# A change to a kernel

A Trainium2 kernel in Tile for eight cores. Each change is traced through the code before it is run; then its result is given, and at the end why.

## The inputs

From the reference program:

~~~python
kernel_name = 'mk_conv_seq_d1_conv_nchw512_2362bf'
_drawn_inputs = setup_float32
def setup_float32(seed: int = 0):
    np.random.seed(seed)
    _w = jnp.asarray
    def _rec_inputs():
        import jax
        import jax.numpy as jnp
        _gk = jax.random.key(0)
        x = 7.22e-05 + 1 * jax.random.normal(jax.random.fold_in(_gk, 1), (16, 512, 32, 32), jnp.float32)
        return x
    x = _rec_inputs()
    def _L0_conv_setup():
        import jax, jax.numpy as jnp
        import numpy as np
        N_HEADS = 8
        N_GROUPS = 32
        EPS = 1e-05
        key = jax.random.key(0)
        ks = jax.random.split(key, 3)
        B, C, H, W = (16, 512, 32, 32)
        x = jax.random.normal(ks[0], (B, C, H, W), dtype=jnp.float32)
        gn_w = jnp.ones((C,), dtype=jnp.float32)
        gn_b = jnp.zeros((C,), dtype=jnp.float32)
        qkv_w = jax.random.normal(ks[1], (3 * C, C), dtype=jnp.float32) * (1.0 / np.sqrt(C))
        qkv_b = jnp.zeros((3 * C,), dtype=jnp.float32)
        proj_w = jax.random.normal(ks[2], (C, C), dtype=jnp.float32) * (1.0 / np.sqrt(C))
        proj_b = jnp.zeros((C,), dtype=jnp.float32)
        return {'x': x, 'gn_w': gn_w, 'gn_b': gn_b, 'qkv_w': qkv_w, 'qkv_b': qkv_b, 'proj_w': proj_w, 'proj_b': proj_b}
    _L0_conv_all = _L0_conv_setup()
    _L0_conv_in = {k: v for k, v in _L0_conv_all.items() if k in ('gn_w', 'gn_b', 'qkv_w', 'qkv_b', 'proj_w', 'proj_b', )}
    del _L0_conv_all
    return {
        "x": x,
        "L0_conv_gn_w": _L0_conv_in["gn_w"],
        "L0_conv_gn_b": _L0_conv_in["gn_b"],
        "L0_conv_qkv_w": _L0_conv_in["qkv_w"],
        "L0_conv_qkv_b": _L0_conv_in["qkv_b"],
        "L0_conv_proj_w": _L0_conv_in["proj_w"],
        "L0_conv_proj_b": _L0_conv_in["proj_b"],
    }
def setup_float32(seed=0):
    import zlib
    import numpy as np
    out = dict(_drawn_inputs(seed))
    spreads = {'L0_conv_gn_w': (1.0, 0.6),
     'L0_conv_gn_b': (0.0, 0.1),
     'L0_conv_qkv_b': (0.0, 0.1),
     'L0_conv_proj_b': (0.0, 0.1)}
    factors = {}
    for name, (base, spread) in spreads.items():
        noise = np.random.default_rng([zlib.crc32(name.encode()), seed]).standard_normal(out[name].shape)
        drawn = base * np.exp(spread * noise) if base else spread * noise
        out[name] = jnp.asarray(drawn.astype(out[name].dtype))
    for name, factor in factors.items():
        out[name] = (out[name] * factor).astype(out[name].dtype)
    return out
def setup_inputs():
    return {k: jnp.asarray(v).astype(jnp.bfloat16) for k, v in setup_float32(0).items()}
~~~

## The kernel

This version passes the check below.

~~~python
from concourse import bass, mybir
from concourse.libnrt import PhysicalAddress, logical_to_physical_core_id, get_dma_mask_from_physical
BF = mybir.dt.bfloat16
F32 = mybir.dt.float32
ALU = mybir.AluOpType
ACTF = mybir.ActivationFunctionType
ENG = mybir.EngineType
def input_shard_spec():
    return {"x": (("core_a", "core_b", "hbm"), None, None, None)}
EPS = 1e-5
NB = 2
NQ = 4
TQ = 256
SCALE = 0.125
def kernel(tc, ins, outs):
    nc = tc.nc
    x, out = ins["x"], outs[0]
    xv = x.rearrange("b (k p) h w -> b p k (h w)", p=128)
    outv = out.rearrange("b (k p) h w -> b p k (h w)", p=128)
    outr = out.rearrange("(r b) c h w -> b r c (h w)", b=NB)
    wq_v = ins["L0_conv_qkv_w"].rearrange("(pr par th d) c -> th par d pr c", pr=4, par=2, th=3, d=64)
    wp_v = ins["L0_conv_proj_w"].rearrange("(ob p) c -> p ob c", p=128)
    bq_v = ins["L0_conv_qkv_b"].rearrange("(pr par th d) -> th pr par d", pr=4, par=2, th=3, d=64)
    with (
        tc.sbuf_pool(name="sb", bufs=1) as sb,
        tc.sbuf_pool(name="small", bufs=2) as small,
        tc.sbuf_pool(name="work", bufs=3) as work,
        tc.sbuf_pool(name="pa", bufs=5) as pa_pool,
        tc.sbuf_pool(name="pp", bufs=9) as pp,
        tc.psum_pool(name="ps_s", bufs=3) as ps_s,
        tc.psum_pool(name="ps_av", bufs=1) as ps_av,
        tc.psum_pool(name="ps_bg", bufs=1) as ps_bg,
        tc.tile_pool(name="dram", bufs=1, space=bass.MemoryType.DRAM) as dpool,
        nc.allow_non_contiguous_dma("small bias loads"),
        tc.manual_schedule(engines={ENG.PE, ENG.Activation}),
    ):
        xs = [[sb.tile([128, 1024], BF, name=f"x{b}{k}") for k in range(4)] for b in range(NB)]
        xn = [[sb.tile([128, 1024], BF, name=f"xn{b}{k}") for k in range(4)] for b in range(NB)]
        wraw = [sb.tile([128, 4, 512], BF, name=f"wraw{t}") for t in range(3)]
        wpraw = sb.tile([128, 4, 512], BF, name="wpraw")
        wT = [[sb.tile([128, 4, 128], BF, name=f"wT{t}{p}") for p in range(4)] for t in range(2)]
        wvT = sb.tile([128, 4, 512], BF, name="wvT")
        wpT = sb.tile([128, 4, 512], BF, name="wpT")
        qT = [[[sb.tile([128, 512], BF, name=f"q{b}{p}{h}") for h in range(2)] for p in range(4)] for b in range(NB)]
        kT = [[sb.tile([128, 1024], BF, name=f"k{b}{p}") for p in range(4)] for b in range(NB)]
        vv = [[sb.tile([128, 8, 65], BF, name=f"v{b}{s}") for s in range(8)] for b in range(NB)]
        ys = [[sb.tile([128, 4, TQ], BF, name=f"y{b}{t}") for t in range(NQ)] for b in range(NB)]
        ident = sb.tile([128, 128], BF, name="ident")
        gmat = sb.tile([128, 128], F32, name="gmat")
        gnrow = sb.tile([12, 128], BF, name="gnrow")
        qkvrow = sb.tile([12, 128], BF, name="qkvrow")
        bias = sb.tile([128, 24], F32, name="bias")
        bvb = sb.tile([128, 4], BF, name="bvb")
        pbias = sb.tile([128, 4], F32, name="pbias")
        mhalf = sb.tile([128, 4], F32, name="mhalf")
        scr = sb.tile([128, 1024], BF, name="scr")
        recv = [[dpool.tile([8, 512, TQ], BF, name=f"r{b}{t}") for t in range(NQ)] for b in range(NB)]
        for k in range(4):
            nc.sync.dma_start(out=xs[0][k][:], in_=xv[0][:, k, :])
        for i, nme in enumerate(("L0_conv_gn_w", "L0_conv_gn_b", "L0_conv_proj_b")):
            nc.gpsimd.dma_start(out=gnrow[4 * i:4 * i + 4, :], in_=ins[nme].rearrange("(k p) -> k p", p=128))
        for th in range(3):
            nc.gpsimd.dma_start(out=qkvrow[4 * th:4 * th + 4, :].rearrange("r (par d) -> r par d", par=2), in_=bq_v[th])
        for th in (1, 0, 2):
            for par in range(2):
                nc.sync.dma_start(out=wraw[th][64 * par:64 * par + 64], in_=wq_v[th, par])
        nc.sync.dma_start(out=wpraw[:], in_=wp_v)
        for k in range(4):
            nc.sync.dma_start(out=xs[1][k][:], in_=xv[1][:, k, :])
        nc.vector.memset(gmat[:], 1.0 / 16.0)
        nc.vector.memset(ident[:], 1.0)
        nc.vector.memset(mhalf[:], -0.5)
        nc.gpsimd.affine_select(out=ident[:], in_=ident[:], pattern=[[-1, 128]], compare_op=ALU.is_equal,
                                fill=0.0, base=0, channel_multiplier=1)
        g3 = gmat[:].rearrange("p (g j) -> p g j", j=16)
        nc.gpsimd.affine_select(out=g3, in_=g3, pattern=[[-16, 8], [0, 16]], compare_op=ALU.is_ge,
                                fill=0.0, base=0, channel_multiplier=1)
        nc.gpsimd.affine_select(out=g3, in_=g3, pattern=[[16, 8], [0, 16]], compare_op=ALU.is_ge,
                                fill=0.0, base=15, channel_multiplier=-1)
        nc.scalar.activation(mhalf[0:1, 0:1], mhalf[0:1, 0:1], ACTF.Exp, scale=0.0)
        nc.vector.memset(mhalf[0:1, 0:1], -0.5)
        def ones_cols(b):
            for s in range(8):
                nc.gpsimd.memset(vv[b][s][:, :, 64:65], 1.0)
        def copy(dst, src, b=None, act=False):
            if act:
                if b is None:
                    nc.scalar.copy(dst, src)
                else:
                    nc.scalar.activation(dst, src, ACTF.Identity, bias=b)
            elif b is None:
                nc.vector.tensor_copy(dst, src)
            else:
                nc.vector.tensor_scalar(dst, src, b, None, op0=ALU.add)
        def s_tile():
            return ps_s.tile([128, 1024], F32, name="S")
        def bg_tile():
            return ps_bg.tile([128, 512], F32, name="BG")
        def w_transpose(pt, src):
            for k in range(4):
                nc.tensor.transpose(pt[:, k], src[:, k * 128:(k + 1) * 128], ident[:])
        def w_unit(dst, src, act):
            pt = bg_tile()[:].bitcast(BF)[:, 0:512].rearrange("p (k o) -> p k o", k=4)
            w_transpose(pt, src)
            copy(dst, pt, act=act)
        def bn_block(b, k, mv):
            st = small.tile([128, 2, 6], F32, name="st")
            for h in range(2):
                nc.vector.bn_stats(st[:, h], xs[b][k][:, h * 512:(h + 1) * 512])
            nc.vector.bn_aggr(mv[:, k], st[:])
        def gn_finish(b, mv, nvar, engines):
            msq = small.tile([128, 4], F32, name="msq")
            if nvar:
                nc.vector.tensor_tensor(msq[:, 0:nvar], mv[:, 0:nvar, 0], mv[:, 0:nvar, 0], op=ALU.mult)
                nc.vector.tensor_tensor(mv[:, 0:nvar, 1], mv[:, 0:nvar, 1], msq[:, 0:nvar], op=ALU.add)
            gp = bg_tile()[:, 0:8]
            nc.tensor.matmul(gp, gmat[:], mv[:].rearrange("p n t -> p (n t)"), start=True, stop=True)
            gs = small.tile([128, 4, 2], F32, name="gs")
            nc.vector.tensor_copy(gs[:].rearrange("p n t -> p (n t)"), gp)
            a = small.tile([128, 4], F32, name="a")
            bb = small.tile([128, 4], F32, name="bb")
            nc.vector.tensor_tensor(msq[:], gs[:, :, 0], gs[:, :, 0], op=ALU.mult)
            nc.vector.tensor_tensor(a[:], gs[:, :, 1], msq[:], op=ALU.subtract)
            nc.vector.tensor_scalar(a[:], a[:], 0.0, EPS, op0=ALU.max, op1=ALU.add)
            nc.gpsimd.tensor_tensor(a[:], a[:], mhalf[:], op=ALU.pow)
            nc.vector.tensor_tensor(a[:], a[:], bias[:, 0:4], op=ALU.mult)
            nc.vector.tensor_tensor(bb[:], gs[:, :, 0], a[:], op=ALU.mult)
            nc.vector.tensor_tensor(bb[:], bias[:, 4:8], bb[:], op=ALU.subtract)
            for k in range(4):
                e = engines[k]
                if e == "act":
                    nc.scalar.activation(xn[b][k][:], xs[b][k][:], ACTF.Identity, scale=a[:, k:k + 1],
                                         bias=bb[:, k:k + 1])
                else:
                    e.tensor_scalar(xn[b][k][:], xs[b][k][:], a[:, k:k + 1], bb[:, k:k + 1],
                                    op0=ALU.mult, op1=ALU.add)
        def qk_mm(ps, b, th, p, h):
            for k in range(4):
                nc.tensor.matmul(ps, wT[th][p][:, k], xn[b][k][:, h * 512:(h + 1) * 512],
                                 start=(k == 0), stop=(k == 3))
        def qk_evac(ps, b, th, p, h, act=False):
            dst = kT[b][p][:, h * 512:(h + 1) * 512] if th else qT[b][p][h][:]
            copy(dst, ps, bias[:, 12 + 4 * th + p:13 + 4 * th + p], act)
        def v_mm(ps, b, s):
            for k in range(4):
                nc.tensor.matmul(ps, xn[b][k][:, s * 128:(s + 1) * 128], wvT[:, k, :],
                                 start=(k == 0), stop=(k == 3))
        def v_evac(ps, b, s, act=False):
            copy(vv[b][s][:, :, 0:64], ps.rearrange("p (h d) -> p h d", d=64), act=act)
        def mm(ps, u):
            (v_mm if u[0] == "v" else qk_mm)(ps, *u[1:])
        def ev(ps, u, act=False):
            (v_evac if u[0] == "v" else qk_evac)(ps, *u[1:], act=act)
        def unit(u, act=False):
            ps = bg_tile()[:]
            mm(ps, u)
            ev(ps, u, act)
        def double(u0, u1):
            ps = s_tile()
            mm(ps[:, 0:512], u0)
            mm(ps[:, 512:1024], u1)
            ev(ps[:, 0:512], u0, act=True)
            ev(ps[:, 512:1024], u1)
        def p_major(b, ts):
            return [(b, t, p, j) for p in range(4) for t in ts for j in range(4)]
        def t_major(b, ts):
            return [(b, t, p, j) for t in ts for p in range(4) for j in range(4)]
        slots = p_major(0, (0, 1)) + p_major(0, (2, 3)) + p_major(1, (0, 1)) + t_major(1, (2, 3))
        n = len(slots)
        P, av, A = {}, {}, {}
        def scores(i):
            b, t, p, j = slots[i]
            ps = s_tile()[:].rearrange("p (h s t) -> p h s t", h=2, s=2)
            for s2 in range(2):
                s = 2 * j + s2
                for h in range(2):
                    r = slice(64 * h, 64 * h + 64)
                    nc.tensor.matmul(ps[:, h, s2], kT[b][p][r, s * 128:(s + 1) * 128],
                                     qT[b][p][t // 2][r, (t % 2) * TQ:(t % 2 + 1) * TQ], start=True, stop=True)
            pt = pp.tile([128, 2, 2, TQ], BF, name="P")
            nc.scalar.activation(pt[:], ps, ACTF.Exp, scale=SCALE)
            P[i] = pt
        def attend(i):
            b, t, p, j = slots[i]
            if j == 0:
                av[0] = ps_av.tile([128, 2, 2, 65], F32, name="AV")
            acc, pt = av[0], P.pop(i)
            for s2 in range(2):
                s = 2 * j + s2
                for tt in range(2):
                    for h in range(2):
                        nc.tensor.matmul(acc[:, tt, h], pt[:, h, s2, tt * 128:(tt + 1) * 128],
                                         vv[b][s][:, 2 * p + h], start=(s == 0 and tt == 0 and h == 0),
                                         stop=(s == 7), skip_group_check=True)
            if j == 3:
                if p == 0:
                    A[b, t] = pa_pool.tile([128, 2, 512], BF, name="A")
                raw = work.tile([128, 2, 2, 65], F32, name="raw")
                nc.vector.tensor_copy(raw[:], acc[:])
                rz = small.tile([128, 4], F32, name="rz")
                rz4 = rz[:].rearrange("p (t h) -> p t h", t=2)
                nc.vector.reciprocal(rz4, raw[:, :, :, 64])
                nc.vector.tensor_tensor(
                    A[b, t][:, :, p * 128:(p + 1) * 128].rearrange("p t (h d) -> p t h d", h=2),
                    raw[:, :, :, 0:64], rz4.unsqueeze(3).to_broadcast([128, 2, 2, 64]), op=ALU.mult)
        hT = {}
        def out_transpose(b, t):
            pt = bg_tile()[:].bitcast(BF).rearrange("p (k t) -> p k t", k=4)
            for tt in range(2):
                for p in range(4):
                    nc.tensor.transpose(pt[:, p, tt * 128:(tt + 1) * 128],
                                        A[b, t][:, tt, p * 128:(p + 1) * 128], ident[:])
            h = work.tile([128, 4, TQ], BF, name="hT")
            nc.vector.tensor_copy(h[:], pt)
            hT[b, t] = h
        def out_proj(b, t, half):
            ps = bg_tile()[:].rearrange("p (o t) -> p o t", o=2)
            h = hT[b, t]
            for o2 in range(2):
                ob = 2 * half + o2
                for k in range(4):
                    nc.tensor.matmul(ps[:, o2], wpT[:, k, ob * 128:(ob + 1) * 128], h[:, k],
                                     start=(k == 0), stop=(k == 3))
            for o2 in range(2):
                ob = 2 * half + o2
                nc.vector.scalar_tensor_tensor(ys[b][t][:, ob], ps[:, o2], pbias[:, ob:ob + 1],
                                               xs[b][ob][:, t * TQ:(t + 1) * TQ], op0=ALU.add, op1=ALU.add)
        ones_cols(0)
        mv0 = sb.tile([128, 4, 2], F32, name="mv0")
        for k in range(3):
            bn_block(0, k, mv0)
        nc.scalar.activation(scr[:], xs[0][3][:], ACTF.Identity, scale=1.0 / 1024, accum_out=mv0[:, 3, 0:1])
        nc.scalar.activation(scr[:], xs[0][3][:], ACTF.Square, scale=1.0 / 32, accum_out=mv0[:, 3, 1:2])
        bp = ps_av.tile([128, 2, 2, 65], F32, name="AV")[:].rearrange("p a b c -> p (a b c)").bitcast(BF)
        nc.tensor.transpose(bp[:, 0:12], gnrow[:], ident[0:12, 0:12])
        nc.tensor.transpose(bp[:, 12:24], qkvrow[:], ident[0:12, 0:12])
        nc.scalar.copy(bias[:], bp[:, 0:24])
        nc.scalar.copy(bvb[:], bp[:, 20:24])
        pt = s_tile()[:].bitcast(BF)[:, 0:1024].rearrange("p (a k o) -> p a k o", a=2, k=4)
        for a, th in enumerate((1, 0)):
            w_transpose(pt[:, a], wraw[th][:, 0])
            nc.scalar.copy(wT[th][0][:], pt[:, a])
        gn_finish(0, mv0, 3, [nc.vector, nc.vector, "act", nc.gpsimd])
        for hp in range(2):
            pt = s_tile()[:].bitcast(BF)[:, 0:1024].rearrange("p (a k o) -> p k a o", a=2, k=4)
            for a in range(2):
                w_transpose(pt[:, :, a], wraw[2][:, 2 * hp + a])
            copy(wvT[:, :, hp * 256:(hp + 1) * 256].rearrange("p k (a o) -> p k a o", a=2), pt, act=True)
        double(("k", 0, 1, 0, 0), ("k", 0, 1, 0, 1))
        unit(("q", 0, 0, 0, 0))
        def wt(th, p):
            return lambda: w_unit(wT[th][p][:], wraw[th][:, p], True)
        def wpt(p):
            return lambda: w_unit(wpT[:, :, p * 128:(p + 1) * 128], wpraw[:, p], True)
        def pb_unit():
            pbp = bg_tile()
            for ob in range(4):
                for k in range(4):
                    nc.tensor.matmul(pbp[:, ob:ob + 1], wpT[:, k, ob * 128:(ob + 1) * 128], bvb[:, k:k + 1],
                                     start=(k == 0), stop=(k == 3))
            nc.vector.tensor_tensor(pbias[:], pbp[:, 0:4], bias[:, 8:12], op=ALU.add)
        V = lambda b, s: ("v", b, s)
        K = lambda b, p, h: ("k", b, 1, p, h)
        Q = lambda b, p, h: ("q", b, 0, p, h)
        early = [
            ((0, 1), [], (V(0, 0), V(0, 1)), [wt(1, 1), wt(0, 1)]),
            ((2, 3), [0], (V(0, 2), V(0, 3)), [lambda: unit(V(0, 4))]),
            ((4, 5), [1], (V(0, 5), V(0, 6)), [lambda: unit(V(0, 7)), wt(1, 2)]),
            ((6, 7), [2, 3, 4], (K(0, 1, 0), K(0, 1, 1)), [lambda: unit(Q(0, 1, 0)), wt(0, 2)]),
        ]
        for ss, atts, dbl, fns in early:
            for i in ss:
                scores(i)
            fns[0]()
            double(*dbl)
            for a in atts:
                attend(a)
            for f in fns[1:]:
                f()
        mv1 = sb.tile([128, 4, 2], F32, name="mv1")
        U = []
        def add(d, e, c, f):
            U.append((d, e, c, f))
        for p in (2, 3):
            if p == 3:
                add(8 * p - 4, 0, 0.25, wt(1, p))
                add(8 * p - 4, 0, 0.25, wt(0, p))
            for h in range(2):
                add(8 * p, 0, 1.05, lambda p=p, h=h: unit(K(0, p, h)))
            add(8 * p, 0, 1.05, lambda p=p: unit(Q(0, p, 0)))
        for p in range(4):
            add(26, 0, 0.25, wpt(p))
            add(32 + 8 * p, 0, 1.05, lambda p=p: unit(Q(0, p, 1)))
        add(30, 0, 0.3, pb_unit)
        for s in range(8):
            add(60 + s, 24, 1.05, lambda s=s: unit(V(1, s)))
        for p in range(4):
            for h in range(2):
                add(62 + 8 * p, 24, 1.05, lambda p=p, h=h: unit(K(1, p, h)))
            add(62 + 8 * p, 24, 1.05, lambda p=p: unit(Q(1, p, 0)))
            add(94 + 4 * p, 24, 1.05, lambda p=p: unit(Q(1, p, 1)))
        for (b, t), e, d in (((0, 0), 32, 60), ((0, 1), 36, 68), ((0, 2), 64, 90), ((0, 3), 68, 96),
                             ((1, 0), 96, 110), ((1, 1), 100, 114), ((1, 2), 116, 121)):
            add(d - 2, e, 0.55, lambda b=b, t=t: out_transpose(b, t))
            add(d - 1, e + 1, 1.05, lambda b=b, t=t: out_proj(b, t, 0))
            add(d, e + 2, 1.05, lambda b=b, t=t: out_proj(b, t, 1))
        U.sort(key=lambda u: u[0])
        i, att, credit = 8, 5, 0.0
        gn1 = False
        while i < n:
            burst = list(range(i, min(i + 3, n)))
            for s in burst:
                scores(s)
            i = burst[-1] + 1
            rate, acc = 0.0, 0.0
            for d, e, c, f in U:
                acc += c
                rate = max(rate, acc / max(d - burst[0], 3))
            credit = max(-1.5, min(credit, 1.5)) + rate * len(burst)
            todo = []
            for u in list(U):
                if (credit > 0.3 * u[2] and u[1] <= burst[0]) or u[0] < i + 3:
                    todo.append(u[3])
                    credit -= u[2]
                    U.remove(u)
            if not gn1 and i >= 12:
                gn1 = True
                for k in range(4):
                    bn_block(1, k, mv1)
                todo.insert(0, lambda: gn_finish(1, mv1, 4, [nc.gpsimd] * 4))
                ones_cols(1)
            atts = list(range(att, burst[0]))
            att = burst[0]
            seq = []
            nu, na = len(todo), len(atts)
            for idx, a in enumerate(atts):
                want = (nu * idx + na - 1) // max(na, 1)
                while nu - len(todo) < want and todo:
                    seq.append(todo.pop(0))
                seq.append(lambda a=a: attend(a))
                if slots[a][3] == 3 and todo:
                    seq.append(todo.pop(0))
            seq += todo
            for f in seq:
                f()
        for u in U:
            u[3]()
        for a in range(att, n):
            attend(a)
        b, t = NB - 1, NQ - 1
        hL = work.tile([128, 4, TQ], BF, name="hT")
        yp = [s_tile()[:].rearrange("p (o t) -> p o t", o=4) for _ in range(1)][0]
        def last_t(ps_):
            pt = bg_tile()[:].bitcast(BF).rearrange("p (k t) -> p k t", k=4)
            for tt in range(2):
                for p in ps_:
                    nc.tensor.transpose(pt[:, p, tt * 128:(tt + 1) * 128],
                                        A[b, t][:, tt, p * 128:(p + 1) * 128], ident[:])
            nc.vector.tensor_copy(hL[:, ps_[0]:ps_[-1] + 1], pt[:, ps_[0]:ps_[-1] + 1])
        last_t([0, 1, 2])
        for ob in range(4):
            nc.tensor.matmul(yp[:, ob], ident[:], xs[b][ob][:, t * TQ:(t + 1) * TQ], start=(ob % 2 == 0), stop=False,
                             skip_group_check=True)
            for k in range(3):
                nc.tensor.matmul(yp[:, ob], wpT[:, k, ob * 128:(ob + 1) * 128], hL[:, k], start=False, stop=False,
                                 skip_group_check=True)
        last_t([3])
        for ob in range(4):
            nc.tensor.matmul(yp[:, ob], wpT[:, 3, ob * 128:(ob + 1) * 128], hL[:, 3], start=False, stop=True,
                             skip_group_check=True)
        for ob in range(4):
            copy(ys[b][t][:, ob], yp[:, ob], pbias[:, ob:ob + 1], act=ob % 2 == 0)
        chunks = [(b, t) for b in range(NB) for t in range(NQ)]
        flat = [recv[b][t] for b, t in chunks]
        with tc.collective(replica_groups=[list(range(8))], shared_outs=[r[:] for r in flat], sems=len(chunks)) as cc:
            for arm in tc.SwitchCoreId([ENG.Pool]):
                rank = arm.logical % 8
                base = arm.logical - rank
                t_phys = logical_to_physical_core_id(base, arm.node_id_4)
                pa = PhysicalAddress.from_phys(t_phys, node_id=arm.node_id_4)
                if rank == 0:
                    cc.wait_entry_barrier(synchronizes=[r[:] for r in flat])
                    tot = sum(get_dma_mask_from_physical(
                        logical_to_physical_core_id(base + r, arm.node_id_4), t_phys).bit_count() for r in range(1, 8))
                    for i, (b, t) in enumerate(chunks):
                        nc.gpsimd.dma_start(outv[b, :, :, t * TQ:(t + 1) * TQ], ys[b][t][:])
                        cc.wait_inc(cc.sems[i], tot, acquire=[flat[i][:]])
                        nc.gpsimd.dma_start(outr[b, 1:8, :, t * TQ:(t + 1) * TQ], flat[i][1:8])
                else:
                    for i, (b, t) in enumerate(chunks):
                        cc.remote_dma(flat[i][rank].rearrange("(k p) t -> p k t", p=128), ys[b][t][:],
                                      remote_sem=cc.sems[i], pid=pa.pnc, routing_id=pa.rid,
                                      dma_engine_mask=get_dma_mask_from_physical(int(arm) % 128, t_phys))
~~~

## The check

Each version is built for the chip and then run in the instruction-level simulator with its race detector on. The run must end, and the outputs must be finite and agree with the reference within bounds. A version can fail by a data race, a semaphore race, a deadlock, NaN or inf, wrong values, a read of memory that it has not written, or a refusal by the build. The simulator fills memory that was never written with NaN and refuses most reads of bytes that still belong to an earlier tile. Tile gives a tile its slot at its first write; tiles of one tag take their slots in the order in which the code first writes them, while other ready work may be reordered; a deadlock over slots is found when the kernel is built.

## Change 1, to the kernel above

~~~diff
--- before.py
+++ after.py
@@ -32,7 +32,7 @@
         tc.psum_pool(name="ps_bg", bufs=1) as ps_bg,
         tc.tile_pool(name="dram", bufs=1, space=bass.MemoryType.DRAM) as dpool,
         nc.allow_non_contiguous_dma("small bias loads"),
-        tc.manual_schedule(engines={ENG.PE, ENG.Activation}),
+        tc.manual_schedule(engines={ENG.PE, ENG.Activation, ENG.DVE}),
     ):
         xs = [[sb.tile([128, 1024], BF, name=f"x{b}{k}") for k in range(4)] for b in range(NB)]
         xn = [[sb.tile([128, 1024], BF, name=f"xn{b}{k}") for k in range(4)] for b in range(NB)]
@@ -108,11 +108,10 @@
             for h in range(2):
                 nc.vector.bn_stats(st[:, h], xs[b][k][:, h * 512:(h + 1) * 512])
             nc.vector.bn_aggr(mv[:, k], st[:])
-        def gn_finish(b, mv, nvar, engines):
+            nc.vector.scalar_tensor_tensor(mv[:, k, 1:2], mv[:, k, 0:1], mv[:, k, 0:1], mv[:, k, 1:2],
+                                           op0=ALU.mult, op1=ALU.add)
+        def gn_finish(b, mv, engines):
             msq = small.tile([128, 4], F32, name="msq")
-            if nvar:
-                nc.vector.tensor_tensor(msq[:, 0:nvar], mv[:, 0:nvar, 0], mv[:, 0:nvar, 0], op=ALU.mult)
-                nc.vector.tensor_tensor(mv[:, 0:nvar, 1], mv[:, 0:nvar, 1], msq[:, 0:nvar], op=ALU.add)
             gp = bg_tile()[:, 0:8]
             nc.tensor.matmul(gp, gmat[:], mv[:].rearrange("p n t -> p (n t)"), start=True, stop=True)
             gs = small.tile([128, 4, 2], F32, name="gs")
@@ -155,11 +154,11 @@
             ps = bg_tile()[:]
             mm(ps, u)
             ev(ps, u, act)
-        def double(u0, u1):
+        def double(u0, u1, act=True):
             ps = s_tile()
             mm(ps[:, 0:512], u0)
+            ev(ps[:, 0:512], u0, act=act)
             mm(ps[:, 512:1024], u1)
-            ev(ps[:, 0:512], u0, act=True)
             ev(ps[:, 512:1024], u1)
         def p_major(b, ts):
             return [(b, t, p, j) for p in range(4) for t in ts for j in range(4)]
@@ -225,22 +224,26 @@
                 ob = 2 * half + o2
                 nc.vector.scalar_tensor_tensor(ys[b][t][:, ob], ps[:, o2], pbias[:, ob:ob + 1],
                                                xs[b][ob][:, t * TQ:(t + 1) * TQ], op0=ALU.add, op1=ALU.add)
+            if half:
+                nc.sync.dma_start(outv[b, :, :, t * TQ:(t + 1) * TQ], ys[b][t][:])
         ones_cols(0)
         mv0 = sb.tile([128, 4, 2], F32, name="mv0")
-        for k in range(3):
+        for k in (0, 2, 3):
             bn_block(0, k, mv0)
-        nc.scalar.activation(scr[:], xs[0][3][:], ACTF.Identity, scale=1.0 / 1024, accum_out=mv0[:, 3, 0:1])
-        nc.scalar.activation(scr[:], xs[0][3][:], ACTF.Square, scale=1.0 / 32, accum_out=mv0[:, 3, 1:2])
+        nc.scalar.activation(scr[:], xs[0][1][:], ACTF.Identity, scale=1.0 / 1024, accum_out=mv0[:, 1, 0:1])
+        nc.scalar.activation(scr[:], xs[0][1][:], ACTF.Square, scale=1.0 / 32, accum_out=mv0[:, 1, 1:2])
         bp = ps_av.tile([128, 2, 2, 65], F32, name="AV")[:].rearrange("p a b c -> p (a b c)").bitcast(BF)
+        pt = s_tile()[:].bitcast(BF).rearrange("p (a k o) -> p a k o", a=4, k=4)
+        w_transpose(pt[:, 0], wraw[1][:, 0])
+        nc.scalar.copy(wT[1][0][:], pt[:, 0])
         nc.tensor.transpose(bp[:, 0:12], gnrow[:], ident[0:12, 0:12])
+        nc.scalar.copy(bias[:, 0:12], bp[:, 0:12])
+        gn_finish(0, mv0, [nc.vector, nc.vector, "act", nc.gpsimd])
+        w_transpose(pt[:, 2], wraw[0][:, 0])
+        nc.scalar.copy(wT[0][0][:], pt[:, 2])
         nc.tensor.transpose(bp[:, 12:24], qkvrow[:], ident[0:12, 0:12])
-        nc.scalar.copy(bias[:], bp[:, 0:24])
+        nc.scalar.copy(bias[:, 12:24], bp[:, 12:24])
         nc.scalar.copy(bvb[:], bp[:, 20:24])
-        pt = s_tile()[:].bitcast(BF)[:, 0:1024].rearrange("p (a k o) -> p a k o", a=2, k=4)
-        for a, th in enumerate((1, 0)):
-            w_transpose(pt[:, a], wraw[th][:, 0])
-            nc.scalar.copy(wT[th][0][:], pt[:, a])
-        gn_finish(0, mv0, 3, [nc.vector, nc.vector, "act", nc.gpsimd])
         for hp in range(2):
             pt = s_tile()[:].bitcast(BF)[:, 0:1024].rearrange("p (a k o) -> p k a o", a=2, k=4)
             for a in range(2):
@@ -279,72 +282,77 @@
                 f()
         mv1 = sb.tile([128, 4, 2], F32, name="mv1")
         U = []
-        def add(d, e, c, f):
-            U.append((d, e, c, f))
+        def add(d, e, c, kind, f):
+            U.append((d, e, c, kind, f))
+        def dbl(d, e, u0, u1):
+            add(d, e, 2.1, "D", lambda: double(u0, u1, act=False))
+        add(20, 0, 0.25, "B", wt(1, 3))
+        add(20, 0, 0.25, "B", wt(0, 3))
         for p in (2, 3):
-            if p == 3:
-                add(8 * p - 4, 0, 0.25, wt(1, p))
-                add(8 * p - 4, 0, 0.25, wt(0, p))
-            for h in range(2):
-                add(8 * p, 0, 1.05, lambda p=p, h=h: unit(K(0, p, h)))
-            add(8 * p, 0, 1.05, lambda p=p: unit(Q(0, p, 0)))
+            dbl(8 * p - 1, 0, K(0, p, 0), K(0, p, 1))
+        dbl(15, 0, Q(0, 2, 0), Q(0, 3, 0))
+        dbl(31, 0, Q(0, 0, 1), Q(0, 1, 1))
+        dbl(47, 0, Q(0, 2, 1), Q(0, 3, 1))
         for p in range(4):
-            add(26, 0, 0.25, wpt(p))
-            add(32 + 8 * p, 0, 1.05, lambda p=p: unit(Q(0, p, 1)))
-        add(30, 0, 0.3, pb_unit)
-        for s in range(8):
-            add(60 + s, 24, 1.05, lambda s=s: unit(V(1, s)))
+            add(26, 0, 0.25, "B", wpt(p))
+        add(30, 0, 0.3, "B", pb_unit)
+        for s in range(0, 8, 2):
+            dbl(62 + s, 24, V(1, s), V(1, s + 1))
         for p in range(4):
-            for h in range(2):
-                add(62 + 8 * p, 24, 1.05, lambda p=p, h=h: unit(K(1, p, h)))
-            add(62 + 8 * p, 24, 1.05, lambda p=p: unit(Q(1, p, 0)))
-            add(94 + 4 * p, 24, 1.05, lambda p=p: unit(Q(1, p, 1)))
-        for (b, t), e, d in (((0, 0), 32, 60), ((0, 1), 36, 68), ((0, 2), 64, 90), ((0, 3), 68, 96),
-                             ((1, 0), 96, 110), ((1, 1), 100, 114), ((1, 2), 116, 121)):
-            add(d - 2, e, 0.55, lambda b=b, t=t: out_transpose(b, t))
-            add(d - 1, e + 1, 1.05, lambda b=b, t=t: out_proj(b, t, 0))
-            add(d, e + 2, 1.05, lambda b=b, t=t: out_proj(b, t, 1))
+            dbl(62 + 8 * p, 24, K(1, p, 0), K(1, p, 1))
+        for p in (0, 2):
+            dbl(62 + 8 * p, 24, Q(1, p, 0), Q(1, p + 1, 0))
+            dbl(94 + 4 * p, 24, Q(1, p, 1), Q(1, p + 1, 1))
+        for (b, t), e, d in (((0, 0), 32, 52), ((0, 1), 36, 60), ((0, 2), 64, 80), ((0, 3), 68, 88),
+                             ((1, 0), 96, 107), ((1, 1), 100, 112), ((1, 2), 116, 122)):
+            add(d - 2, e, 0.55, "B", lambda b=b, t=t: out_transpose(b, t))
+            add(d - 1, e + 1, 1.05, "B", lambda b=b, t=t: out_proj(b, t, 0))
+            add(d, e + 2, 1.05, "B", lambda b=b, t=t: out_proj(b, t, 1))
         U.sort(key=lambda u: u[0])
         i, att, credit = 8, 5, 0.0
         gn1 = False
         while i < n:
-            burst = list(range(i, min(i + 3, n)))
+            rate, acc = 0.0, 0.0
+            for d, e, c, kind, f in U:
+                acc += c
+                rate = max(rate, acc / max(d - i, 3))
+            credit = max(-3.0, min(credit, 3.0))
+            D = next((u for u in U if u[3] == "D" and u[1] <= i), None)
+            B = next((u for u in U if u[3] == "B" and u[1] <= i), None)
+            first = min((u for u in (D, B) if u), key=lambda u: u[0], default=None)
+            if D and not (D is first and (credit + 3 * rate > 1.0) or D[0] < i + 3):
+                D = None
+            if B and not (credit + 3 * rate > 0.4 * B[2] + (2.1 if D else 0) or B[0] < i + 3):
+                B = None
+            burst = list(range(i, min(i + (2 if D else 3), n)))
             for s in burst:
                 scores(s)
             i = burst[-1] + 1
-            rate, acc = 0.0, 0.0
-            for d, e, c, f in U:
-                acc += c
-                rate = max(rate, acc / max(d - burst[0], 3))
-            credit = max(-1.5, min(credit, 1.5)) + rate * len(burst)
-            todo = []
-            for u in list(U):
-                if (credit > 0.3 * u[2] and u[1] <= burst[0]) or u[0] < i + 3:
-                    todo.append(u[3])
+            credit += rate * len(burst)
+            fill = []
+            for u in (D, B):
+                if u:
+                    fill.append(u[4])
                     credit -= u[2]
                     U.remove(u)
             if not gn1 and i >= 12:
                 gn1 = True
                 for k in range(4):
                     bn_block(1, k, mv1)
-                todo.insert(0, lambda: gn_finish(1, mv1, 4, [nc.gpsimd] * 4))
+                gn_finish(1, mv1, [nc.gpsimd] * 4)
                 ones_cols(1)
-            atts = list(range(att, burst[0]))
-            att = burst[0]
-            seq = []
-            nu, na = len(todo), len(atts)
-            for idx, a in enumerate(atts):
-                want = (nu * idx + na - 1) // max(na, 1)
-                while nu - len(todo) < want and todo:
-                    seq.append(todo.pop(0))
-                seq.append(lambda a=a: attend(a))
-                if slots[a][3] == 3 and todo:
-                    seq.append(todo.pop(0))
-            seq += todo
-            for f in seq:
+            while att < burst[0]:
+                a, att = att, att + 1
+                attend(a)
+                if slots[a][3] == 3 and att < burst[0]:
+                    if fill:
+                        fill.pop(0)()
+                    elif i - att <= 6:
+                        break
+            for f in fill:
                 f()
         for u in U:
-            u[3]()
+            u[4]()
         for a in range(att, n):
             attend(a)
         b, t = NB - 1, NQ - 1
@@ -370,6 +378,7 @@
                              skip_group_check=True)
         for ob in range(4):
             copy(ys[b][t][:, ob], yp[:, ob], pbias[:, ob:ob + 1], act=ob % 2 == 0)
+        nc.sync.dma_start(outv[b, :, :, t * TQ:(t + 1) * TQ], ys[b][t][:])
         chunks = [(b, t) for b in range(NB) for t in range(NQ)]
         flat = [recv[b][t] for b, t in chunks]
         with tc.collective(replica_groups=[list(range(8))], shared_outs=[r[:] for r in flat], sems=len(chunks)) as cc:
@@ -383,9 +392,9 @@
                     tot = sum(get_dma_mask_from_physical(
                         logical_to_physical_core_id(base + r, arm.node_id_4), t_phys).bit_count() for r in range(1, 8))
                     for i, (b, t) in enumerate(chunks):
-                        nc.gpsimd.dma_start(outv[b, :, :, t * TQ:(t + 1) * TQ], ys[b][t][:])
                         cc.wait_inc(cc.sems[i], tot, acquire=[flat[i][:]])
-                        nc.gpsimd.dma_start(outr[b, 1:8, :, t * TQ:(t + 1) * TQ], flat[i][1:8])
+                        for r in range(1, 8):
+                            nc.gpsimd.dma_start(outr[b, r, :, t * TQ:(t + 1) * TQ], flat[i][r])
                 else:
                     for i, (b, t) in enumerate(chunks):
                         cc.remote_dma(flat[i][rank].rearrange("(k p) t -> p k t", p=128), ys[b][t][:],
~~~

### Trace

1. Hunks in diff order.
 - `manual_schedule` gains `ENG.DVE`: VectorE follows code order.
 - `bn_block` gains an in-place `scalar_tensor_tensor` on `mv[:, k, 1:2]`; `gn_finish` loses its `nvar` block.
 - `double` takes `act` and evacuates half 0 before the second matmul group. Tag S, two banks.
 - `out_proj` adds a sync store from `ys` to `outv` when `half` is 1.
 - Prologue: block 1 instead of 3 goes to ScalarE; `bias` is filled in two copies; one S tile holds both first weight transposes.
 - The unit list `U` becomes kinds "D" (doubles) and "B" (BG units) with new deadlines.
 - The loop takes at most one D and one B per burst and lets `att` lag. Tags P (9), A (5), BG (1).
 - The tail gets a sync store for the last chunk; rank 0 drops its own store and splits the gather store into seven.

2. Statistics. `mv[:, k, 1] = mean*mean + var`, operands [128,1] in SBUF, written by `bn_aggr` just before. `for k in (0, 2, 3)` plus the two `accum_out` writes to `mv0[:, 1, 0:1]` and `mv0[:, 1, 1:2]` cover all four columns. For image 1, `range(4)` covers all. The `gmat` matmul reads only written columns. Closed.

3. Prologue PSUM. S is 1024 fp32, so 2048 bf16, viewed as a=4, k=4, o=128; index 0 lies in bank 0 and index 2 (element 1024, byte 2048) in bank 1. Does `w_transpose(pt[:, 2], ...)` collide with the ScalarE read of `pt[:, 0]`? Different banks, and Tile orders same-bank pairs. `bias[:, 0:12]` is written before `gn_finish` reads 0:8; `bias[:, 12:24]` is written before the first `qk_evac`. `bp[:, 12:24]` is transposed after the read of 0:12; the Trainium skill's PSUM page says a transpose clears written bits, not other data. Closed.

4. P slots (9). The early section has scores 0..7 with attends 0,1 done, at most six live. In the loop a break needs `i - att <= 6`, and the next burst adds at most three, so nine live. That fits exactly. Without a break, `att = burst[0]`. Closed.

5. Lagging attends against `out_transpose`. A break occurs only after j==3, so `att` is then a multiple of 4 and at least i-6. For (0,0), e=32: i>=32 gives att>=28, and the last write of that A is slot 27. For (0,1), e=36: att>=32, last write slot 31. For (0,2), e=64: att>=60, slot 59. For (1,0), e=96: att>=92, slot 91. For (1,2), e=116: att>=112, slot 111. All closed by the multiple of 4.

6. The unit list: is every weight written before its user? The writers of `wT[0][p]` are: p=0 in the prologue, `wt(0, 1)` and `wt(0, 2)` in `early`, and `add(20, 0, 0.25, "B", wt(0, 3))`. Nothing else writes `wT[0][3]`. A reader is `dbl(15, 0, Q(0, 2, 0), Q(0, 3, 0))`, since `Q(0,3,0)` is `qk_mm(..., th=0, p=3, h=0)` with operand `wT[0][3][:, k]`. Its deadline is 15, against 20 for the writer. Sorted head of U: K(0,2) 15, Q(0,2)/Q(0,3) 15, wt(1,3) 20, wt(0,3) 20, K(0,3) 23. Which runs first must come from the loop.

7. Trip 1, i=8, credit 0. Prefix rates: 2.1/7=0.3, 4.2/7=0.6, 4.7/12, 6.8/15; the later prefixes stay below 0.6 (near deadline 88 about 43.9/80=0.55). Rate 0.6. D is K(0,2) and is first; 1.8 > 1.0, so it is taken. B is wt(1,3): 1.8 > 0.1+2.1 is false and 20 < 11 is false, so B is dropped. Burst 8,9; i=10; credit 1.2-2.1=-0.9. Attends 5,6,7, then K(0,2).

8. Trip 2, i=10. Prefix rates: 2.1/5=0.42; at deadline 88 about 41.8/78=0.536, the largest. D is the Q pair: -0.9+1.61=0.71 > 1.0 is false and 15 < 13 is false, so D is dropped. B is wt(1,3): 0.71 > 0.1, taken. Burst 10,11,12; i=13; credit -0.9+1.61-0.25=0.46. `gn1` fires here, then attends 8,9, then wt(1,3).

9. Trip 3, i=13. Rate is at least 2.1/max(2,3)=0.7. D is the Q pair, first, and 15 < 16 forces it anyway. B is wt(0,3): 0.46+2.1=2.56 > 2.2, taken in the same trip. Could B still go ahead of D? `for u in (D, B):` appends D first, and both `fill.pop(0)()` and `for f in fill:` keep that order. So `double(Q(0,2,0), Q(0,3,0))` is emitted before `w_unit(wT[0][3][:], ...)`.

10. Does anything repair the order? PE is in `manual_schedule`, and Tile's dependency for a read points to earlier writes; here there is none. A small error in the rates does not help: if wt(0,3) missed trip 3 it would come still later, and only one B ran before, wt(1,3). Hence four matmuls read `wT[0][3]`, 128x512 bf16, with no earlier write to that tile. It is an `sb` tile with its own name, so it is never filled under another name, and a tile with no write has no slot yet. The fault holds on every schedule.

11. Remaining places. wt(1,3) runs in trip 2, ahead of K(0,3), whose deadline is 23. `wpt` (26) sorts before `pb_unit` (30) among the B units, and both sort before `out_proj` (51 on). In rank 0's arm the stores to `outr[b, r]` follow `cc.wait_inc` and touch rows 1..7, disjoint from `outv`. The sync stores of `ys` now run on every core into that core's `out`; whether these are separate buffers is not in the printed lines.

12. Forecast. The ranking puts first the unwritten weight tile, certain and met in the third trip of the main loop, for both cores' programs and all ranks alike. If the read were let through it would bring NaN into `qT[0][3][0]`, but the read itself comes first. The store on other ranks is only a possible concern. The version should fail by reading memory that was never written.

Verdict before the run: it reads memory that it has not written, or goes out of bounds (chance of passing: 3 in 100).

### Result

The version read memory that it had not written, or went out of bounds.

~~~text
concourse.bass_interp.WorkerFailure: Worker process crashed during simulation: 1 (exit code 1), 2 (exit code 1), 3 (exit code 1), 4 (exit code 1), 5 (exit code 1), 6 (exit code 1), 7 (exit code 1), 8 (exit code 1)
Worker 1 raised RuntimeError: Attempt to read data for sbuf tensor wT03_145 (id: 29) accessed memory that's uninitialized
(The other workers' errors are in this exception's `raised`, and on stderr.)
~~~

## Trying a fix

Steps 6 and 9 find it: `wT03` in the message is `wT[0][3]`, read by `Q(0, 3, 0)` in trip 3 ahead of `wt(0, 3)`; workers 1 to 8 run that order alike. Trip 2 already runs one weight unit, so that unit has to be `wt(0, 3)`.

~~~diff
--- before.py
+++ after.py
@@ -287,6 +287,6 @@
         def dbl(d, e, u0, u1):
             add(d, e, 2.1, "D", lambda: double(u0, u1, act=False))
+        add(20, 0, 0.25, "B", wt(0, 3))
         add(20, 0, 0.25, "B", wt(1, 3))
-        add(20, 0, 0.25, "B", wt(0, 3))
         for p in (2, 3):
             dbl(8 * p - 1, 0, K(0, p, 0), K(0, p, 1))
~~~

Equal deadlines and costs leave every burst as it was. Trip 2 writes `wT[0][3]`, trip 3 runs the Q pair and then `wt(1, 3)`, and trip 4 at i=15 runs `K(0, 3)` with about 1.12 against 1.0. The later doubles, recounted, all precede their scores; the last is taken at i=94, for slot 104. The narrow point is that K(0,3) now follows its weight by one trip. The sync stores on the other ranks remain the larger unknown. Chance of passing: 86 in 100.

The patched version passed the check.

The pass confirms that the Q pair in trip 3 now finds its weight written; no chip ran the patched version. The swap cures the fault: it adds no order beyond the writer's place and gives up no part of the change. It still rests on credit and deadlines, with `K(0, 3)` one trip behind `wt(1, 3)`. Appending `wt(0, 3)` to the last `early` row would place the writer before the loop outright.

## Why change 1 failed

PE keeps code order, and a read gains no dependency on a later write. By the code, the order between D and B units rests on deadlines, earliest slots (`u[1]`), credit and fill order, and not on what the units read and write. Before the change one sorted list held `wt(0, p)` for p=3 at 20 and `unit(Q(0, p, 0))` at 24; the change merged that query unit with `Q(0, 2, 0)` at 15 and left the weight unit at 20. A chip would be harmed too (not run): the stationary operand would be whatever SBUF held, giving wrong queries.

The trace in hindsight. Step 9 decided it, resting on steps 6 to 8; their rates and credits recount correctly (0.6, -0.9, about 0.536, 0.46, 2.56 against 2.2). In step 9's trip the double is popped after attend 11 and `wt(0, 3)` follows attend 12, which confirms the stated order.

One phrase is off: step 12 says "for both cores' programs"; there are eight cores.

The open doubt of steps 11 and 12, the sync stores of `ys` on every rank, stands unchanged in the patched version, so it does not fail this check. The P-slot count of nine in step 4 and the attend bounds of step 5 also stand in that version.

To carry over. When a change regroups scheduled work and gives a merged unit the earlier deadline of its members, compare that deadline with the writer of every operand of every member. Where two queues are drained separately, check also which one is emitted first in a shared trip.
